# A change to a kernel

A Trainium2 kernel in raw Bass. Each change is traced through the code before it is run; then its result is given, and at the end why.

## The inputs

From the reference program:

~~~python
kernel_name = 'mk_xattn_ffn_d1_seqx_r4_72a2ea'
~~~

The reference program's inputs, by name, type and shape:

~~~text
x: float32 [32, 128, 256]
ctx_1024: float32 [32, 128, 256]
L0_xattn_igate_kernel: float32 [768, 4]
L0_xattn_igate_bias: float32 [4]
L0_xattn_fgate_kernel: float32 [768, 4]
L0_xattn_fgate_bias: float32 [4]
L0_xattn_outnorm_scale: float32 [256]
L0_ffn_router_w: float32 [8, 256]
L0_ffn_w1: float32 [8, 256, 1024]
L0_ffn_w2: float32 [8, 1024, 256]
~~~

## The kernel

This version passes the check below. Parts that the changes do not touch are left out, as marked.

~~~python
from contextlib import ExitStack
import numpy as np
import concourse.bass as bass
from concourse import mybir
ALU = mybir.AluOpType
ACT = mybir.ActivationFunctionType
AX = mybir.AxisListType
F32, F16, BF16 = mybir.dt.float32, mybir.dt.float16, mybir.dt.bfloat16
I32, U8 = mybir.dt.int32, mybir.dt.uint8
P = 128
NB, S, D = 32, 128, 256
NH, DH = 4, 64
NE, HID = 8, 1024
G = 4
NG = NB // G
NT = NB * S
CK = D // P
# ... lines 18 to 25 left out
LAST = NG - 1
SLOTS = 8
TABLE = PER * (TILES // PER + 1)
XR, XT, HR, YO, RW = 3, 2, 3, 3, 6
# ... lines 30 to 35 left out
STEADY = 3
# ... lines 37 to 57 left out
def after(eng, sem, value):
    if value <= 0:
        return
    eng.wait_ge(sem, value)
def tile_of(step, slot):
    return PER * (step - STEADY) + slot
def build(nc, x, ctx_n, ctx_t, gate_w_in, gate_b_in, gamma, rw_t, w1, w2, cf, cb, pad_rows, out):
    with ExitStack() as stack:
# ... lines 66 to 113 left out
        mm_ = sb("mm", [P, G, NH])
# ... lines 115 to 179 left out
        VB = [A2, A0, A1, A2]
        QB = [A2, A0]
        TB = [A1, A2]
        def router_rows(g):
            return rT_early if g < STEADY else rT_late
        def turn_bank(g, h):
            return HB[h] if g < STEADY + 2 else QB[h]
        def decay_bank(g):
            return YB if g < STEADY + 1 else A0
        def max_bank(g):
            return YB[:, 2 * P:3 * P] if g < STEADY + 1 else A1[:, 0:P]
        def router_bank(g, h):
            return [XB, YB][h] if g < STEADY else TB[h]
        XP = XB[:, 0:CK * P]
        Y = YB[:, 0:D]
# ... lines 195 to 197 left out
        LG = SB[:, 96:96 + G * NE]
        RK = SB[:, 128:128 + G * NE]
# ... lines 200 to 208 left out
        s_wh = sem("weights_high")
        s_wl = sem("weights_low")
        s_x = sem("x_loaded")
        s_xa = sem("x_again_loaded")
        s_k = [sem(f"keys_loaded{p}") for p in range(2)]
        s_c = sem("ctx_loaded")
        s_bn1 = sem("x_stats")
        s_mv1 = sem("x_mean_var")
        s_ve1 = sem("x_var_eps")
        s_rs1 = sem("x_rstd")
        s_nm1 = sem("x_shift")
# ... lines 220 to 222 left out
        s_gt = sem("gates_summed")
        s_gb = sem("gates_biased")
# ... lines 225 to 229 left out
        s_csb = sem("gate_cumsum_copied")
# ... lines 231 to 262 left out
        s_lgc = sem("logits_copied")
# ... lines 264 to 297 left out
        def group(g):
            return g if 0 <= g < NG else None
        def steps(step):
            for t in range(STEADY, NG + 1):
                step(t, group(t), group(t + 1), group(t + 2), group(t - 1))
        def slots(t):
            return range(SLOTS if t < NG else TILES - PER * (NG - STEADY) + 2)
# ... lines 305 to 312 left out
        def _(sp):
# ... lines 314 to 320 left out
            def load_k(g):
                after(sp, s_kq, 2 * (g - 1))
                sp.dma_start(kT[g % 2][:, :, :, :], ctx_t[:, G * g:G * (g + 1)]).then_inc(s_k[g % 2], 16)
# ... lines 324 to 400 left out
                            sp.wait_ge(s_pr, 1)
                            for e in range(NE):
                                pad_rows_of(e)
                        load_rows(i + 2)
                    if j == 0 and f is not None:
                        load_k(f)
                    if j == 1 and w is not None:
                        load_x_again(w)
                    if j == 3 and f is not None:
                        load_c(m + 1)
                    if j == 4 and w is not None:
                        store_x1(w)
            steps(step)
            sp.wait_ge(s_oa, 16 * TILES)
            sp.wait_ge(s_x1o, 16 * NG)
        @block.tensor
        def _(pe):
            pe.wait_ge(s_cst, N_CST)
            pe.wait_ge(s_gws, 1)
            def turn(g, h):
                if h == 0:
                    pe.wait_ge(s_xn, g + 1)
                if g < STEADY + 2:
                    after(pe, s_qk, 2 * (g - 1) + h + 1)
                elif h == 0:
                    after(pe, s_u, 4 * (g - 1))
                    after(pe, s_sq, 4 * (g - 1))
                    after(pe, s_qk, 2 * g - 1)
                else:
                    after(pe, s_scan, g)
                    after(pe, s_lA, g)
                    after(pe, s_qk, 2 * g)
                for b2 in range(2):
                    for j in range(CK):
# ... lines 435 to 451 stand in the diff
                after(pe, s_sa, g - 1)
                after(pe, s_tb, NL * (g - 3) + 1)
                pe.matmul(CS, tri, lf[:, :, :], start=True, stop=True).then_inc(s_csp, 1)
            def decay_turn(g):
                pe.wait_ge(s_ax, g + 1)
                if g < STEADY + 1:
                    after(pe, s_mm, g)
                    after(pe, s_rTc, 2 * (g - 1))
                else:
                    after(pe, s_u, 4 * (g - 1) + 2)
                    after(pe, s_sq, 4 * (g - 1) + 2)
                    after(pe, s_qk, 2 * (g + 1))
                pe.transpose(decay_bank(g)[:, 0:P], at[:, :, :].rearrange("p b j -> p (b j)"), ident).then_inc(s_lt, 1)
            def max_turn(g):
                pe.wait_ge(s_scan, g + 1)
                if g < STEADY + 1:
                    pe.wait_ge(s_lA, g + 1)
                else:
                    after(pe, s_u, 4 * (g - 1) + 3)
                    after(pe, s_sq, 4 * (g - 1) + 3)
                pe.transpose(max_bank(g), ms[:, :], ident).then_inc(s_mt, 1)
            mask = cbf[:, B_MASK:B_MASK + P].unsqueeze(1).to_broadcast([P, NH, P])
            def logd(g, few):
                if few[0] == 0:
                    pe.wait_ge(s_lA, g + 1)
                    pe.wait_ge(s_rM, g + 1)
                    pe.wait_ge(s_mm, g + 1)
                    if g <= STEADY:
                        after(pe, s_u, 4 * g)
                        after(pe, s_sq, 4 * g)
                    else:
                        after(pe, s_rTc, 2 * g)
                        pe.wait_ge(s_qk, 2 * min(g + 2, NG))
                else:
                    pe.wait_ge(s_dt, 4 * g + 3)
                for b in few:
                    pe.matmul(DB[b][:, :].rearrange("p (h n) -> p h n", h=NH), cbf[:, B_IDENT:B_IDENT + P], mask,
                              start=True, stop=False)
                for b in few:
# ... lines 491 to 493 left out
            def scores(g, h):
# ... lines 495 to 497 left out
                for b2 in range(2):
                    b = 2 * h + b2
                    for hp in range(2):
                        for par in range(2):
                            rows_ = slice(DH * par, DH * par + DH)
                            o = KB[par][:, (2 * b2 + hp) * P:(2 * b2 + hp + 1) * P]
                            mm = pe.matmul(o, kT[g % 2][rows_, b, hp, :], qT[g % 2][rows_, b, hp, :],
                                           start=True, stop=True)
                mm.then_inc(s_kq, 1)
            def values(g, b):
                pe.wait_ge(s_ct, 4 * g + (4 if b else 2))
                if b == 0:
                    pe.wait_ge(s_vc, g + 1)
                    pe.wait_ge(s_dt, 4 * g + 4)
                if b == 3:
                    pe.wait_ge(s_u, 4 * g + 1)
                    pe.wait_ge(s_sq, 4 * g + 1)
                for h4 in range(NH):
                    c0 = (2 * (b % 2) + h4 // 2) * P
                    mm = pe.matmul(VB[b][:, h4 * (DH + 1):(h4 + 1) * (DH + 1)],
                                   ct[b // 2][:, h4 % 2, c0:c0 + P], vt[:, b, h4, :], start=True, stop=True)
                mm.then_inc(s_pv, 1)
            def router_turn(g, h):
                pe.wait_ge(s_xn2, 2 * g + h + 1)
                pe.wait_ge(s_u, 4 * g + 4)
                pe.wait_ge(s_sq, 4 * g + 4)
                if g < STEADY:
                    after(pe, s_rTc, 2 * (g - 1) + h + 1)
                    pe.wait_ge(s_mm, g + 2)
                elif h == 0:
                    pe.wait_ge(s_mm, min(g + 2, NG))
                else:
                    pe.wait_ge(s_qk, 2 * min(g + 3, NG) - 1)
                for b2 in range(2):
                    for j in range(CK):
                        mm = pe.transpose(router_bank(g, h)[:, (2 * b2 + j) * P:(2 * b2 + j + 1) * P],
                                          rowb[:, 2 * h + b2, j * P:(j + 1) * P], ident)
                mm.then_inc(s_rt, 1)
            def logits(g):
# ... lines 537 to 543 stand in the diff
                        mm = pe.matmul(LG[:, b * NE:(b + 1) * NE], router_rows(g)[:, b, j, :], rwT[:, j, :],
                                       start=(j == 0), stop=(j == CK - 1))
                mm.then_inc(s_lg, 1)
            def ranks(g):
                pe.wait_ge(s_msk, g + 1)
                pe.wait_ge(s_gb, min(g + 3, NG))
                q = msk[g % 2]
                pe.matmul(RK, tri_h, q[:, 1:G + 1, :], start=True, stop=False, skip_group_check=True)
                for n in range(G):
                    mm = pe.matmul(RK[:, n * NE:], ones_h, q[:, 0:G - n, :], start=False,
                                   stop=(n == G - 1), skip_group_check=True)
                mm.then_inc(s_rank, 1)
            def counts(g):
                pe.wait_ge(s_cum, g + 1)
                pe.matmul(CN, ones_h, msk[(g + 1) % 2][:, 0, :], start=True, stop=True).then_inc(s_cnt, 1)
            def tile_turn(i):
                if i == 0:
                    pe.wait_ge(s_rTc, 2 * STEADY)
                pe.wait_ge(s_xr[i % XR], 16 * (i // XR + 1))
                after(pe, s_xth, i)
                after(pe, s_xtc, i)
                for j in range(CK):
                    mm = pe.transpose(XP[:, j * P:(j + 1) * P], xrow[i % XR][:, j * P:(j + 1) * P], ident)
                mm.then_inc(s_xtp, 1)
            words = {}
            def expert(i):
                if i // PER not in words:
                    words[i // PER] = pe.value_load(word[0:1, i // PER:i // PER + 1], min_val=0, max_val=8 ** PER - 1)
                return (words[i // PER] >> (3 * (i % PER))) & (NE - 1)
            experts = {}
            wbytes = wall[:, :, :].bitcast(U8).rearrange("p e n -> p (e n)")
            def weights(i, at, n):
                return wbytes[:, bass.ds(experts[i] * EXPERT + 2 * at, 2 * n)].bitcast(F16)
            def hidden(i, a):
                if a == 0:
                    if i == 0:
                        pe.wait_ge(s_wl, 2 * NE)
                        pe.wait_ge(s_wh, 2 * NE)
                        pe.wait_ge(s_qk, 2 * (STEADY + 2))
                    if i % PER == 0:
                        pe.wait_ge(s_tab, 2 * (min(i // PER, LAST - 1) + 1))
                    experts[i] = pe.snap(expert(i), min_val=0, max_val=NE - 1)
                    pe.wait_ge(s_xth, i + 1)
                    pe.wait_ge(s_xtc, i + 1)
                after(pe, s_gf, 2 * (i - 1) + a + 1)
                after(pe, s_gh, 2 * (i - 1) + a + 1)
                for m4 in range(4):
                    m = 4 * a + m4
                    o = HB[a][:, m4 * P:(m4 + 1) * P]
                    for c in range(CK):
                        hi = weights(i, c * HID + m * P, P)
                        lo = weights(i, W1 + c * HID + m * P, P)
                        pe.matmul(o, hi, xT[i % XT][:, c, :], start=(c == 0), stop=False)
                        pe.matmul(o, hi, xT[i % XT][:, CK + c, :], start=False, stop=False)
                        mm = pe.matmul(o, lo, xT[i % XT][:, c, :], start=False, stop=(c == CK - 1))
                mm.then_inc(s_h, 1)
            def output(i, a):
                q = (2 * i + a) % HR
                pe.wait_ge(s_gh, 2 * i + a + 1)
                pe.wait_ge(s_glo, 2 * i + a + 1)
                if a == 0:
                    after(pe, s_yo, i)
                for m4 in range(4):
                    w = 2 * W1 + (4 * a + m4) * 2 * D
                    pe.matmul(YB[:, :], gh[q][:, m4, :], weights(i, w, 2 * D), start=(a == 0 and m4 == 0), stop=False)
                    mm = pe.matmul(Y, gl[q][:, m4, :], weights(i, w, D), start=False, stop=(a == 1 and m4 == 3))
                mm.then_inc(s_m2, 1)
            def attend(g):
                logd(g, (0, 1, 2))
                scores(g, 0)
                logd(g, (3,))
                scores(g, 1)
            def window(w):
# ... lines 617 to 646 stand in the diff
            cumsum(0)
            decay_turn(0)
            max_turn(0)
            pe.wait_ge(s_cbf, 16)
            attend(0)
            turn(1, 0)
            turn(1, 1)
            window(0)
            window(1)
            window(2)
            tile_turn(0)
            def step(t, w, m, f, r):
# ... lines 659 to 674 stand in the diff
                    if live(i - 1):
                        output(i - 1, 0)
                    if j == 0 and w is not None and not ahead:
                        scores(w, 1)
                    if j == 1 and m is not None:
                        cumsum(m)
                    if j == 2 and m is not None:
                        decay_turn(m)
                    if j == 3 and m is not None:
                        max_turn(m)
                    if j == 4 and f is not None:
                        turn(f, 0)
                        turn(f, 1)
                    if j == 5 and w is not None:
                        router_turn(w, 0)
# ... lines 690 to 698 stand in the diff
                        values(w, 2)
                    if live(i - 1):
                        output(i - 1, 1)
                    if j == 0 and w is not None:
# ... lines 703 to 708 stand in the diff
            act.preload_act_table_set("natural_log_exp_and_others")
            act.wait_ge(s_cst, N_CST)
            def x_norm(g, h):
                if h == 0:
                    act.wait_ge(s_nm1, g + 1)
                for b in range(2 * h, 2 * h + 2):
                    ins = act.activation(xin[:, b, :], xin[:, b, :], ACT.Identity, bias=nm1[:, b:b + 1],
                                         scale=rs1[:, b:b + 1])
                if h == 1:
                    ins.then_inc(s_xn, 1)
            def turned(g, h):
                act.wait_ge(s_tq, 2 * g + h + 1)
                if h == 0:
                    after(act, s_kq, 2 * (g - 1))
                    after(act, s_tb, NL * (g - 3))
                act.activation(qT[g % 2][:, 2 * h:2 * h + 2, :, :],
                               turn_bank(g, h)[:, :].rearrange("p (b j n) -> p b j n", b=2, j=CK), ACT.Copy
                               ).then_inc(s_qk, 1)
            def log_sigmoid(g):
                act.wait_ge(s_gb, g + 1)
                act.activation(ga[:, :, :], gsb[:, :, NH:2 * NH], ACT.Abs).then_inc(s_ga, 1)
                act.wait_ge(s_ga, g + 1)
                act.activation(ge[:, :, :], ga[:, :, :], ACT.Exp, scale=-1.0).then_inc(s_ge, 1)
                act.wait_ge(s_ge, g + 1)
                after(act, s_lf, g)
                act.activation(gl_[:, :, :], ge[:, :, :], ACT.Ln, bias=1.0).then_inc(s_gl, 1)
            def rows_left(g):
                act.wait_ge(s_scan, g + 1)
                after(act, s_d, 4 * g)
                act.activation(lA[:, :], decay_bank(g)[:, 0:P], ACT.Identity, bias=cst[:, C_LB:C_LB + 1],
                               scale=cst[:, C_LA:C_LA + 1]).then_inc(s_lA, 1)
            def floor(g):
                act.wait_ge(s_mm, g + 1)
                after(act, s_n, 5 * (g - 1) + 2)
                act.activation(en[:, :], mm_[:, :, :].rearrange("p b h -> p (b h)"), ACT.Exp, scale=-1.0
                               ).then_inc(s_en, 1)
            def decay(g, b):
# ... lines 746 to 749 left out
                if b == 2 and g > STEADY:
# ... lines 751 to 762 left out
            def weights_high(half):
                e = half // 2
                act.wait_ge(s_w[half], 16)
                after(act, s_wl, half)
                if half % 2 == 0:
                    act.activation(wall[:, e, 0:W1], first_stage(e), ACT.Copy, scale=WSCALE).then_inc(s_wh, 1)
                else:
                    act.activation(wall[:, e, 2 * W1:].rearrange("p (m k n) -> p m k n", m=MK, k=2)[:, :, 0, :],
                                   second_stage(e).rearrange("p (m n) -> p m n", m=MK), ACT.Copy, scale=WSCALE
                                   ).then_inc(s_wh, 1)
            def x1_norm(g, h):
                if h == 0:
                    act.wait_ge(s_nm2, g + 1)
                    after(act, s_sc, 16 * 2 * G * g)
                for b in range(2 * h, 2 * h + 2):
                    ins = act.activation(rowb[:, b, 0:D], xres[:, b, :], ACT.Identity, bias=nm2[:, b:b + 1],
                                         scale=rs2[:, b:b + 1])
                ins.then_inc(s_xn2, 1)
            def router_turned(g, h):
                act.wait_ge(s_rt, 2 * g + h + 1)
                if h == 0:
                    after(act, s_lg, g)
                    act.wait_ge(s_pv, 4 * g + 4)
                act.activation(router_rows(g)[:, 2 * h:2 * h + 2, :, :],
                               router_bank(g, h)[:, :].rearrange("p (b j n) -> p b j n", b=2, j=CK), ACT.Copy
                               ).then_inc(s_rTc, 1)
            def gelu(i, a):
                act.wait_ge(s_h, 2 * i + a + 1)
                after(act, s_glo, 2 * (i - 1) + a + 1)
                act.activation(gf[a], HB[a][:, :], ACT.Gelu, scale=1.0 / WSCALE).then_inc(s_gf, 1)
                after(act, s_m2, 2 * i + a + 1 - HR)
                act.activation(gh[(2 * i + a) % HR][:, :, :], HB[a][:, :].rearrange("p (m n) -> p m n", m=4), ACT.Gelu,
                               scale=1.0 / WSCALE).then_inc(s_gh, 1)
            def tile_high(i):
                act.wait_ge(s_xtp, i + 1)
                after(act, s_h, 2 * (i - XT) + 2)
                act.activation(xT[i % XT][:, 0:CK, :], XP.rearrange("p (j n) -> p j n", j=CK), ACT.Copy
                               ).then_inc(s_xth, 1)
            def weigh(i):
                act.wait_ge(s_m2, 2 * i + 2)
                act.wait_ge(s_cw, i + 1)
# ... lines 804 to 819 stand in the diff
                values(w, 3)
                if w == 0:
# ... lines 822 to 844 stand in the diff
            turned(0, 1)
            weights_high(0)
            log_sigmoid(0)
            rows_left(0)
            weights_high(1)
            floor(0)
            for b in range(G - 1):
                decay(0, b)
            weights_high(2)
            x_norm(1, 0)
            x_norm(1, 1)
            decay(0, G - 1)
            turned(1, 0)
            turned(1, 1)
            window(0)
            window(1)
            window(2)
            tile_high(0)
            def step(t, w, m, f, r):
                ahead = t == STEADY
                if w is not None and not ahead:
                    act.preload_act_table_set("natural_log_exp_and_others")
                    floor(w)
                    for b in range(G - 1):
                        decay(w, b)
                if m is not None:
                    log_sigmoid(m)
                if w is not None and not ahead:
                    decay(w, G - 1)
                if w is not None:
                    act.preload_act_table_set("gelu_and_others")
                for j in slots(t):
                    i = tile_of(t, j)
                    if live(i):
# ... lines 879 to 895 left out
                    if j == 3 and f is not None:
                        x_norm(f, 0)
                        x_norm(f, 1)
                    if j == 4 and f is not None:
                        turned(f, 0)
                        turned(f, 1)
# ... lines 902 to 909 left out
        def _(dve):
# ... lines 911 to 913 left out
            def x_stats(g):
                dve.wait_ge(s_x, 16 * (g + 1))
                for b in range(G):
                    dve.bn_stats(st1[:, b, :], xin[:, b, :]).then_inc(s_bn1, 1)
            def x_moments(g):
                after(dve, s_ve1, g)
                for b in range(G):
                    dve.wait_ge(s_bn1, G * g + b + 1)
                    dve.bn_aggr(mv1[:, b, :], st1[:, b, :]).then_inc(s_mv1, 1)
            def x_shift(g):
                dve.wait_ge(s_rs1, g + 1)
                after(dve, s_xn, g)
                dve.scalar_tensor_tensor(nm1[:, :], mv1[:, :, 0], -1.0, rs1[:, :], ALU.mult, ALU.mult
                                         ).then_inc(s_nm1, 1)
# ... lines 928 to 961 left out
            def weights_low(half):
                e = half // 2
                dve.wait_ge(s_wh, half + 1)
                if half % 2 == 0:
                    dve.scalar_tensor_tensor(wall[:, e, W1:2 * W1], first_stage(e), WSCALE, wall[:, e, 0:W1],
                                             ALU.mult, ALU.subtract).then_inc(s_wl, 1)
                else:
                    v = wall[:, e, 2 * W1:].rearrange("p (m k n) -> p m k n", m=MK, k=2)
                    dve.scalar_tensor_tensor(v[:, :, 1, :], second_stage(e).rearrange("p (m n) -> p m n", m=MK),
                                             WSCALE, v[:, :, 0, :], ALU.mult, ALU.subtract).then_inc(s_wl, 1)
            def gates_biased(g):
                dve.wait_ge(s_gt, g + 1)
                after(dve, s_lf, g)
                after(dve, s_ax, g)
                after(dve, s_ga, g)
                after(dve, s_vc, g)
                dve.tensor_tensor(gsb[:, :, :], SF.rearrange("p (b j) -> p b j", b=G), gate_b[:, :, :], ALU.add
                                  ).then_inc(s_gb, 1)
            def log_forget(g):
                dve.wait_ge(s_gb, g + 1)
# ... lines 982 to 985 left out
            def decay_in(g):
# ... lines 987 to 993 left out
                dve.tensor_copy(csb[:, :, :], cs).then_inc(s_csb, 1)
# ... lines 995 to 1007 left out
            def max_token(g):
                dve.wait_ge(s_mt, g + 1)
                dve.wait_ge(s_csb, g + 1)
# ... lines 1011 to 1013 left out
            def router(g, j):
                r = NR * g
                if j == 0:
                    dve.wait_ge(s_lg, g + 1)
                    dve.tensor_copy(lg[:, :, :], LG.rearrange("p (b e) -> p b e", b=G)).then_inc(s_lgc, 1)
                elif j == 1:
                    dve.wait_ge(s_lgc, g + 1)
# ... lines 1021 to 1058 left out
                elif j == 13:
                    dve.wait_ge(s_msk, g + 1)
                    after(dve, s_rank, g)
                    with nc.allow_low_precision(reason="counts under 2048 are exact in 16 bits"):
# ... lines 1063 to 1070 left out
            def meta(g, j):
                if j == 0:
                    dve.wait_ge(s_e21, g + 1)
                    dve.tensor_scalar(den[:, :], e21[:, :], 1.0, WSCALE, ALU.add, ALU.mult).then_inc(s_me, 1)
                elif j == 1:
                    dve.wait_ge(s_sa, g + 1)
                    after(dve, s_sc, 16 * 2 * G * g)
                    with nc.allow_low_precision(reason="one term of the sum is a whole number, the others are zero"):
                        dve.reduce_sum(slot[:, :, :], sa[:, :, :, :], AX.X).then_inc(s_slot, 1)
                elif j == 2:
                    dve.wait_ge(s_me, NM * g + 2)
                    dve.reciprocal(c1[:, :], den[:, :]).then_inc(s_me, 1)
                    dve.tensor_copy(rowb[:, :, D].bitcast(I32), cst[:, C_TOK + G * g:C_TOK + G * (g + 1)])
                    dve.tensor_copy(rowb[:, :, D + 3], km1[:, :])
                elif j == 3:
                    dve.wait_ge(s_me, NM * g + 3)
                    dve.tensor_tensor(rowb[:, :, D + 2], e21[:, :], c1[:, :], ALU.mult).then_inc(s_me, 1)
                elif j == 4:
                    dve.wait_ge(s_me, NM * g + 4)
                    dve.tensor_tensor(rowb[:, :, D + 1], c1[:, :], rowb[:, :, D + 2], ALU.subtract
                                      ).then_inc(s_meta, 1)
# ... lines 1092 to 1116 left out
            def list_step(s, j):
# ... lines 1118 to 1175 left out
                                  ALU.subtract).then_inc(s_glo, 1)
            def weigh(i):
                dve.wait_ge(s_yx, i + 1)
                after(dve, s_oa, 16 * (i - YO + 1))
                dve.scalar_tensor_tensor(yo[i % YO], Y, cw[i % RW][:, :], yx, ALU.mult, ALU.add
                                         ).then_inc(s_yo, 1)
            def tile_low(i):
                dve.wait_ge(s_xth, i + 1)
                dve.tensor_tensor(xT[i % XT][:, CK:2 * CK, :], XP.rearrange("p (j n) -> p j n", j=CK),
                                  xT[i % XT][:, 0:CK, :], ALU.subtract).then_inc(s_xtc, 1)
            def row_weights(i):
                k, o = i % XR, i % RW
                dve.wait_ge(s_xr[k], 16 * (i // XR + 1))
                after(dve, s_cw, i)
                dve.tensor_scalar(cw0[:, :], xrow[k][:, D + 3:D + 4], ekey[:, i:i + 1],
                                  xrow[k][:, D + 1:D + 2], ALU.is_equal, ALU.mult).then_inc(s_cw0, 1)
                dve.wait_ge(s_cw0, i + 1)
                after(dve, s_yo, i - RW + 1)
                after(dve, s_oa, 16 * (i - RW + 1))
                dve.tensor_copy(dst[o][:, :], xrow[k][:, D:D + 1].bitcast(I32))
                dve.tensor_tensor(cw[o][:, :], cw0[:, :], xrow[k][:, D + 2:D + 3], ALU.add).then_inc(s_cw, 1)
            dve.memset(at[:, :, :], 0.0)
            dve.memset(dn[:, :], 0.0)
            x_stats(0)
            dve.wait_ge(s_gw, 16)
            dve.tensor_tensor(gate_w[:, CK:2 * CK, :], gate_w[:, CK:2 * CK, :], gate_w[:, 2 * CK:3 * CK, :], ALU.add
                              ).then_inc(s_gws, 1)
            x_moments(0)
            x_shift(0)
            dve.wait_ge(s_cst, N_CST)
            dve.wait_ge(s_cbf, 16)
            dve.tensor_copy(msk[0][:, 0, :], base_h).then_inc(s_gws, 1)
            dve.wait_ge(s_gws, 2)
            def middle(g):
                cummax(g)
# ... lines 1211 to 1217 stand in the diff
                        list_step(w - 1, 0)
                    log_forget(w + 1)
# ... lines 1220 to 1241 stand in the diff
                head_gamma(w)
                scores(w + 1, 0, 0)
                scores(w + 1, 0, 1)
                residual(w)
                x1_stats(w)
                x1_moments(w)
# ... lines 1248 to 1261 stand in the diff
            decay_in(0)
            middle(0)
            weights_low(1)
            x_stats(1)
            x_moments(1)
            scores(0, 0, 0)
            scores(0, 0, 1)
            x_shift(1)
            weights_low(2)
            scores(0, 1, 0)
            scores(0, 1, 1)
            window(0)
            window(1)
            window(2)
            tile_low(0)
            row_weights(0)
            def step(t, w, m, f, r):
                listed = r is not None and r > 0
                if r is not None:
                    slots_of(r)
                    if listed:
                        list_step(r, 0)
                    for n in range(1, 5):
                        meta(r, n)
                for j in slots(t):
                    i = tile_of(t, j)
                    if j == 0 and w is not None and t > STEADY:
                        scores(w, 0, 0)
                        scores(w, 0, 1)
                    if live(i):
                        low(i, 0)
                    if j == 0 and m is not None:
                        log_forget(m)
                    if j == 0 and w is not None and t > STEADY:
                        scores(w, 1, 0)
                        scores(w, 1, 1)
                    if j == 1 and listed:
                        for n in range(1, 8):
                            list_step(r, n)
# ... lines 1301 to 1308 left out
                    if j == 3 and f is not None:
                        x_shift(f)
# ... lines 1311 to 1314 left out
                    if j == 2 and f is not None:
                        x_stats(f)
# ... lines 1317 to 1327 left out
                    if j == 1 and listed:
                        for n in range(8, 16):
                            list_step(r, n)
                    if j == 2 and m is not None:
                        cummax(m)
                    if j == 2 and f is not None:
                        x_moments(f)
# ... lines 1335 to 1347 left out
                    if j == 7 and f is not None:
                        gates_biased(f)
                    if j == 7 and w is not None:
                        meta(w, 0)
            steps(step)
        @block.gpsimd
        def _(pool):
# ... lines 1355 to 1358 left out
            def x_rstd(g):
                pool.wait_ge(s_mv1, G * (g + 1))
                pool.tensor_scalar(ve1[:, :], mv1[:, :, 1], EPS, None, ALU.add).then_inc(s_ve1, 1)
                pool.wait_ge(s_ve1, g + 1)
                after(pool, s_xn, g)
                after(pool, s_nm1, g)
                pool.tensor_tensor(rs1[:, :], ve1[:, :], mhalf[:, 0:G], ALU.pow).then_inc(s_rs1, 1)
# ... lines 1366 to 1368 left out
                pool.wait_ge(s_ve2, g + 1)
                after(pool, s_xn2, 2 * g)
                pool.tensor_tensor(rs2[:, :], ve2[:, :], mhalf[:, 0:G], ALU.pow).then_inc(s_rs2, 1)
            def centre(g):
                pool.wait_ge(s_gb, g + 1)
                pool.wait_ge(s_c, 16 * (g + 1))
                after(pool, s_pv, 4 * g)
                pool.tensor_tensor(vt[:, :, :, 0:DH], ctn[:, :, :].rearrange("p b (h d) -> p b h d", h=NH),
                                   gsb[:, :, 2 * NH:GC].unsqueeze(3).to_broadcast([P, G, NH, DH]),
                                   ALU.subtract).then_inc(s_vc, 1)
            def head_rstd(g):
                pool.wait_ge(s_n, 5 * g + 5)
                after(pool, s_hn, g)
                pool.tensor_tensor(hrs[:, :], hv[:, :], mhalf[:, :], ALU.pow).then_inc(s_hrs, 1)
            def router_exp(g):
                pool.wait_ge(s_d21, g + 1)
                after(pool, s_meta, g)
                pool.tensor_tensor(e21[:, :], euler[:, :], d21[:, :], ALU.pow).then_inc(s_e21, 1)
            def scatter(g, b):
                if b == 0:
                    pool.wait_ge(s_xn2, 2 * (g + 1))
                    pool.wait_ge(s_meta, g + 1)
                    pool.wait_ge(s_slot, g + 1)
                for k in range(2):
                    pool.indirect_dma_start(
                        out=rows[:, :], out_offset=bass.IndirectOffsetOnAxis(ap=slot[:, k, b:b + 1], axis=0),
                        in_=rowb[:, b, :], in_offset=None).then_inc(s_sc, 16)
            def add(i):
                if i % PER == 0:
                    pool.wait_ge(s_x1o, 16 * min(i // PER + 2, NG))
                pool.wait_ge(s_yo, i + 1)
                pool.wait_ge(s_cw, i + 1)
                after(pool, s_oa, 16 * i)
                pool.indirect_dma_start(
# ... lines 1403 to 1422 stand in the diff
            x_rstd(1)
            window(0)
            window(1)
            window(2)
            def step(t, w, m, f, r):
                for j in slots(t):
                    i = tile_of(t, j)
                    if j in (0, 1) and r is not None:
                        scatter(r, j)
                    if j == 1 and m is not None:
                        centre(m)
                    if j == 2 and w is not None:
                        head_rstd(w)
                    if j == 3 and f is not None:
                        x_rstd(f)
                    if j == 3 and r is not None:
                        scatter(r, j)
                    if j == 3 and w is not None:
                        x1_rstd(w)
                    if j == 2 and r is not None:
                        scatter(r, j)
                    if live(i - 2):
                        if i - 2 == PER * (LAST - 1):
                            pool.wait_ge(s_spare, 16 * 2)
                        add(i - 2)
                    if j == 7 and w is not None:
                        router_exp(w)
            steps(step)
            pool.wait_ge(s_oa, 16 * TILES)
def constants():
    part = np.arange(P)
    cf = np.zeros((P, C_F32), np.float32)
    cf[:, C_IDENT:C_IDENT + P] = np.eye(P)
    cf[:, C_TRI:C_TRI + P] = part[:, None] <= part[None]
# ... lines 1457 to 1484 left out
def laid_out(inputs):
    a = {n: np.asarray(v, np.float32) for n, v in inputs.items()}
    x, ctx = a["x"], a["ctx_1024"]
    gates = np.concatenate([a["L0_xattn_igate_kernel"], a["L0_xattn_fgate_kernel"]], 1)
    gw = np.zeros((3 * CK, P, GC), np.float32)
    gw[:, :, 0:2 * NH] = gates.reshape(3 * CK, P, 2 * NH)
# ... lines 1491 to 1522 left out
~~~

## The check

Each version is built for the chip and then run in the instruction-level simulator with its race detector on. The run must end, and the outputs must be finite and agree with the reference within bounds. A version can fail by a data race, a semaphore race, a deadlock, NaN or inf, wrong values, a read of memory that it has not written, or a refusal by the build. The simulator fills memory that was never written with NaN and refuses most reads of bytes that still belong to an earlier tile.

## Change 1, to the kernel above

~~~diff
--- before.py
+++ after.py
@@ -435,17 +435,19 @@
                         mm = pe.transpose(turn_bank(g, h)[:, (2 * b2 + j) * P:(2 * b2 + j + 1) * P],
                                           xin[:, 2 * h + b2, j * P:(j + 1) * P], ident)
                 mm.then_inc(s_tq, 1)
-            def gates(g):
-                pe.wait_ge(s_k[g % 2], 16 * (g // 2 + 1))
-                after(pe, s_lgc, g - 1)
-                after(pe, s_csb, g)
-                for b in range(G):
+            def gates(g, few=range(G)):
+                if few[0] == 0:
+                    pe.wait_ge(s_k[g % 2], 16 * (g // 2 + 1))
+                    after(pe, s_lgc, max(0, g - 2) if g < STEADY + 2 else g - 1)
+                    after(pe, s_csb, g)
+                for b in few:
                     pe.wait_ge(s_qk, 2 * g + b // 2 + 1)
                     for j in range(2 * CK):
                         left = qT[g % 2][:, b, j, :] if j < CK else kT[g % 2][:, b, j - CK, :]
                         mm = pe.matmul(SF[:, b * GC:(b + 1) * GC], left, gate_w[:, j, :],
                                        start=(j == 0), stop=(j == 2 * CK - 1))
-                mm.then_inc(s_gt, 1)
+                if few[-1] == G - 1:
+                    mm.then_inc(s_gt, 1)
             def cumsum(g):
                 pe.wait_ge(s_lf, g + 1)
                 pe.wait_ge(s_gb, g + 1)
@@ -537,7 +539,7 @@
                 after(pe, s_tb, NL * (g - 2) + 1)
                 after(pe, s_sa, g)
                 pe.wait_ge(s_csb, min(g + 2, NG))
-                pe.wait_ge(s_gb, min(g + 2, NG))
+                pe.wait_ge(s_gb, g + 3 if g < STEADY else min(g + 2, NG))
                 for b in range(G):
                     pe.wait_ge(s_rTc, 2 * g + b // 2 + 1)
                     for j in range(CK):
@@ -617,30 +619,28 @@
                 values(w, 0)
                 values(w, 1)
                 if w > 0:
+                    ranks(w - 1)
+                    if w > 1:
+                        counts(w - 1)
+                    turn(w + 2, 0)
+                    turn(w + 2, 1)
                     cumsum(w + 1)
                 values(w, 2)
                 if w > 0:
                     decay_turn(w + 1)
                 values(w, 3)
-                if w > 0:
-                    max_turn(w + 1)
-                else:
+                if w == 0:
                     gates(1)
-                turn(w + 2, 0)
-                turn(w + 2, 1)
-                if w == 0:
+                    turn(2, 0)
+                    turn(2, 1)
                     cumsum(1)
                     decay_turn(1)
-                    max_turn(1)
+                max_turn(w + 1)
                 attend(w + 1)
+                gates(w + 2)
                 router_turn(w, 0)
                 router_turn(w, 1)
                 logits(w)
-                gates(w + 2)
-                if w < STEADY - 1:
-                    ranks(w)
-                    if w > 0:
-                        counts(w)
             turn(0, 0)
             turn(0, 1)
             gates(0)
@@ -659,16 +659,18 @@
                 ahead = t == STEADY
                 if w is not None and not ahead:
                     logd(w, (0, 1, 2))
-                if r is not None:
+                if r is not None and not ahead:
                     ranks(r)
-                    if r > 0:
-                        counts(r)
+                    counts(r)
                 for j in slots(t):
                     i = tile_of(t, j)
                     if live(i):
                         hidden(i, 0)
                     if live(i + 1):
                         tile_turn(i + 1)
+                    if j == 0 and ahead:
+                        ranks(r)
+                        counts(r)
                     if j == 0 and w is not None and not ahead:
                         scores(w, 0)
                         logd(w, (3,))
@@ -690,9 +692,11 @@
                     if j == 6 and w is not None:
                         logits(w)
                     if j == 7 and f is not None:
-                        gates(f)
+                        gates(f, (0, 1))
                     if live(i):
                         hidden(i, 1)
+                    if j == 7 and f is not None:
+                        gates(f, (2,))
                     if j == 0 and w is not None:
                         values(w, 0)
                         values(w, 1)
@@ -703,6 +707,8 @@
                         values(w, 3)
                     if j == 5 and w is not None:
                         router_turn(w, 1)
+                    if j == 7 and f is not None:
+                        gates(f, (3,))
             steps(step)
         @block.scalar
         def _(act):
@@ -804,16 +810,14 @@
                 after(act, s_yo, i)
                 act.activation(yx, YX, ACT.Copy, scale=cw[i % RW][:, :]).then_inc(s_yx, 1)
             def window(w):
-                first = 3 + 4 * w
-                if w > 0:
-                    log_sigmoid(w + 1)
-                weights_high(first)
+                first = 4 + 4 * w
+                if w == 0:
+                    weights_high(3)
                 values(w, 0)
-                if w > 0:
-                    x_norm(w + 2, 0)
                 values(w, 1)
                 if w > 0:
-                    x_norm(w + 2, 1)
+                    turned(w + 2, 0)
+                    turned(w + 2, 1)
                 values(w, 2)
                 if w > 0:
                     rows_left(w + 1)
@@ -822,23 +826,26 @@
                     x_norm(2, 0)
                     x_norm(2, 1)
                     log_sigmoid(1)
-                weights_high(first + 1)
-                turned(w + 2, 0)
-                turned(w + 2, 1)
+                weights_high(first)
                 if w == 0:
+                    turned(2, 0)
+                    turned(2, 1)
                     rows_left(1)
                 floor(w + 1)
                 for b in range(G - 1):
                     decay(w + 1, b)
-                weights_high(first + 2)
+                weights_high(first + 1)
                 decay(w + 1, G - 1)
                 x1_norm(w, 0)
                 x1_norm(w, 1)
                 router_turned(w, 0)
                 router_turned(w, 1)
+                weights_high(first + 2)
+                if w < STEADY - 1:
+                    log_sigmoid(w + 2)
+                    x_norm(w + 3, 0)
+                    x_norm(w + 3, 1)
                 weights_high(first + 3)
-                if w == STEADY - 1:
-                    weights_high(first + 4)
             x_norm(0, 0)
             x_norm(0, 1)
             turned(0, 0)
@@ -1211,7 +1218,7 @@
                 rows_right(g)
                 max_token(g)
             def window(w):
-                first = 3 + 4 * w
+                first = 4 + 4 * w
                 if w > 0:
                     slots_of(w - 1)
                     if w > 1:
@@ -1220,22 +1227,20 @@
                     for n in range(1, 5):
                         meta(w - 1, n)
                     decay_in(w + 1)
-                x_stats(w + 2)
-                x_moments(w + 2)
-                weights_low(first)
-                x_shift(w + 2)
-                if w > 0:
+                    weights_low(first - 1)
                     middle(w + 1)
-                if w > 1:
-                    for n in range(1, 16):
-                        list_step(w - 1, n)
+                else:
+                    x_stats(2)
+                    x_moments(2)
+                    weights_low(3)
+                    x_shift(2)
                 for n in range(6):
                     head_var(w, n)
                 if w == 0:
                     gates_biased(1)
                     log_forget(1)
                     decay_in(1)
-                weights_low(first + 1)
+                weights_low(first)
                 if w == 0:
                     middle(1)
                 head_norm(w)
@@ -1248,14 +1253,22 @@
                 scores(w + 1, 1, 0)
                 scores(w + 1, 1, 1)
                 x1_shift(w)
+                weights_low(first + 1)
+                if w > 1:
+                    for n in range(1, 16):
+                        list_step(w - 1, n)
+                if w < STEADY - 1:
+                    x_stats(w + 3)
+                    x_moments(w + 3)
+                gates_biased(w + 2)
                 weights_low(first + 2)
+                if w < STEADY - 1:
+                    x_shift(w + 3)
                 for n in range(14):
                     router(w, n)
-                weights_low(first + 3)
+                meta(w, 0)
                 if w == STEADY - 1:
-                    weights_low(first + 4)
-                gates_biased(w + 2)
-                meta(w, 0)
+                    weights_low(first + 3)
             weights_low(0)
             gates_biased(0)
             log_forget(0)
@@ -1403,20 +1416,22 @@
                     out=out[:, :], out_offset=bass.IndirectOffsetOnAxis(ap=dst[i % RW][:, 0:1], axis=0),
                     in_=yo[i % YO], in_offset=None, compute_op=ALU.add).then_inc(s_oa, 16)
             def window(w):
-                if w > 0:
+                if w == 0:
+                    x_rstd(2)
+                else:
                     scatter(w - 1, 0)
-                x_rstd(w + 2)
-                if w > 0:
                     scatter(w - 1, 1)
                 head_rstd(w)
-                if w > 0:
+                if w == 0:
+                    centre(1)
+                else:
                     scatter(w - 1, 2)
                     scatter(w - 1, 3)
-                else:
-                    centre(1)
                 x1_rstd(w)
                 if w > 0:
                     centre(w + 1)
+                if w < STEADY - 1:
+                    x_rstd(w + 3)
                 router_exp(w)
             x_rstd(0)
             centre(0)
~~~

### Trace

1. Hunks in order.
- PE `gates(g, few)`: can be split by batch. The `s_lgc` wait becomes `max(0, g-2)` for g < 5. Writes SF in bank SB, one `s_gt` increment per group.
- PE `logits`: `s_gb` wait becomes g+3 for g < 3.
- PE `window`: `ranks`/`counts` of w-1 and `turn(w+2)` move up before `cumsum(w+1)`; `gates(w+2)` moves before the router turns.
- PE `step`: at t=3, `ranks`/`counts` go after the first `hidden` and `tile_turn`; `gates(f)` is split over slot 7.
- ACT `window`: `turned(w+2)` moves between `values(w,1)` and `values(w,2)` for w > 0. `log_sigmoid` and `x_norm` move to the end of the previous window. Weight indices shift by one.
- DVE `window`: `list_step(w-1, 1..15)` moves from after `middle(w+1)` to after `x1_shift(w)`. `x_stats`, `x_moments`, `x_shift` and `gates_biased` move; weight indices shift.
- Pool `window`: `x_rstd(w+3)` goes late, `x_rstd(2)` stays in window 0.

2. Weight halves. ACT before the windows does 0, 1, 2. Window 0 does 3, then first=4: 4, 5, 6, 7. Window 1: 8 to 11. Window 2: 12 to 15. That is 16 = 2*NE halves. DVE: 0, 1, 2; window 0 does 3, 4, 5, 6; window 1 (first=8) does first-1=7, then 8, 9, 10; window 2 does 11, 12, 13, 14 and finally first+3=15. Both lists ascend without a gap, so `s_wh >= half+1` and `s_wl >= half` name the right halves.

3. Groups of x. DVE statistics: 2 and 3 in window 0, 4 in window 1. Pool `x_rstd`: 2, 3 in window 0, 4 in window 1. ACT `x_norm`: 2, 3, then 4. Steps begin with f=5. `log_sigmoid`: 1 and 2 in window 0, 3 in window 1, 4 from `step` with m=4. Each group occurs once and in order. The SP window order is left out, so the load side cannot be traced line by line.

4. Does `gates(w+2)` overwrite SB data still being read? Window 2, g=4: `s_lgc >= 2` covers `logits(1)`, and `s_csb >= 4` covers `decay_in(3)`, which on DVE comes after `slots_of(1)` and `list_step(1, 0)`. `logits(2)` waits `s_gb >= 5`, so `gates_biased(4)` has finished reading SF. `ranks(2)` waits `s_gb >= 5` too. These readers are fenced by semaphores, not by queue order alone.

5. Can `gates_biased(w+2)` be reached before `logits(w)` needs it? On DVE it precedes `router(w, 0)`, and on PE `gates(w+2)` precedes `logits(w)`. For w=0, `s_gt >= 3`, `s_lf >= 2`, `s_ga >= 2`, `s_vc >= 2` come from `gates(2)`, `log_forget(1)`, `log_sigmoid(1)`, `centre(1)`, all earlier on their queues. No cycle among these in window 0.

6. PE `turn(w+2)` early, w=1, g=3: `s_xn >= 4` comes from `x_norm(3)` in ACT window 0. `s_qk >= 2*2+1` comes from `turned(2)` in window 0. `values(1,1)` before it waits `s_ct >= 8`, so the products of `scores(1)` have been consumed. PE reaches it.

7. ACT `turned(w+2)` early. Its waits at h == 0 are `after(act, s_kq, 2 * (g - 1))` and `after(act, s_tb, NL * (g - 3))`. For w=1, g=3: `s_kq >= 4`, given by `scores(1, ·)` in `attend(1)`; the `s_tb` value is 0 and `after` returns. Window 1 passes. For w=2, g=4: `s_kq >= 6`, given by `attend(2)`, and `s_tb >= NL`. The question is who supplies NL increments by then.

8. The numbering of `s_tb`. The first list is r=1, since `w > 1` guards it in windows and `r > 0` in steps. `cumsum(3)` waits `NL*(3-3)+1 = 1` and `logits(2)` waits `NL*(2-2)+1 = 1`: one increment from `list_step(1, 0)`, a group's remaining increments filling up to NL. In `step`, `turned(f)` at slot 4 waits `NL*(f-3) = NL*r`, after DVE has issued `list_step(r, 0..15)` by slot 1. So `s_tb >= NL` means all of list 1. The body of `list_step` and the value of NL are left out. With NL equal to 1 step 0 alone would satisfy it, but the distinct forms `NL*k` and `NL*k+1`, and NM and NR counting steps in `meta` and `router`, point to a per-step count.

9. DVE window 2 after the change: `slots_of(1)`, `list_step(1,0)`, `log_forget(3)`, `meta`, `decay_in(3)`, `weights_low(11)`, `middle(3)`, head work, `weights_low(12)`, `scores(3, 0, ·)`, residual and x1 work, `scores(3, 1, ·)`, `x1_shift(2)`, `weights_low(13)`, and only then `list_step(1, 1..15)`. Even ahead of the other work, `weights_low(12)` waits `s_wh >= 13`.

10. ACT supplies `s_wh = 13` by `weights_high(12)`, which in window 2 stands after `values(2,3)`, after `turned(4, 0)`. ACT sits in `turned(4, 0)` at `s_tb >= NL`. So ACT waits for list 1, DVE cannot reach steps 1 to 15 of it before `weights_low(12)`, and that needs ACT. `rows_left(3)` and `decay(3, ·)`, needed for the decay work and scores of group 3, stand behind the same ACT wait. No other engine issues `list_step`.

11. Was this order open before? The removed DVE lines ran `list_step(w-1, 1..15)` straight after `middle(w+1)`, and ACT ran `turned(w+2)` after `rows_left(w+1)`, so the list could finish before ACT asked. Both movements together turn the wait round. `weights_low(11)` ahead of it is no help: it needs only `weights_high(11)` from window 1.

12. Remaining places. Split `gates(f)`: only `few[-1] == 3` increments `s_gt`, and calls (0,1), (2,), (3,) keep the order; the head waits run once. Ranks at t=3 still follow `s_msk >= 3` and `s_gb >= 5`, and `cumsum(4)` still waits `s_sa`. No fault was found there ranking above the cycle.

13. Forecast: window 2 stops with ACT in `turned(4, 0)` on `s_tb`, DVE no later than `weights_low(12)` on `s_wh`, and PE starved behind them. The cycle follows from program order, independent of timing; the only reservation is the unseen NL.

Verdict before the run: it deadlocks (chance of passing: 6 in 100).

### Result

The version deadlocked.

~~~text
DeadlockException: Deadlock detected!
simulate(): machine quiescent with 11 timeline(s) still parked — deadlock:
  Core 0: DVE waits for PE, PE waits for ACT, ACT waits for DVE.
  Core 0: DVE is stuck at I-16568 (EventSemaphore, just before kernel.py:1019): gate_max_transposed (Sem151) is 3 and must be >= 4. PE I-1852 (Matmult, kernel.py:474) would add 1, but PE is stuck at it; 4 more instructions would add to it.
  Core 0: PE is stuck at I-1852 (Matmult, kernel.py:474): gate_rows_left (Sem149) is 3 and must be >= 4. ACT I-14655 (Activation, kernel.py:744) would add 1, but comes 5 instructions after I-14647, where ACT is stuck; 4 more instructions would add to it.
  Core 0: ACT is stuck at I-14647 (Activation, kernel.py:730): list_steps (Sem191) is 1 and must be >= 18. DVE I-16624 (TensorTensor, kernel.py:1138) would add 1, but comes 33 instructions after I-16568, where DVE is stuck; 110 more instructions would add to it.
  Core 0: SP is stuck at I-112 (DMACopy, kernel.py:32
~~~

## Trying a fix

Step 10 found the cycle: ACT in `turned(4, 0)` has `list_steps` 1 of 18. DVE stops earlier than named there, in `max_token(3)`, whose `s_mt` needs PE's `s_lA`. List 1 must therefore precede `middle(3)`; its old place would not do. The SP line is cut.

~~~diff
--- before.py
+++ after.py
@@ -1229,4 +1229,7 @@
                     decay_in(w + 1)
                     weights_low(first - 1)
+                    if w > 1:
+                        for n in range(1, 16):
+                            list_step(w - 1, n)
                     middle(w + 1)
                 else:
@@ -1255,7 +1258,4 @@
                 x1_shift(w)
                 weights_low(first + 1)
-                if w > 1:
-                    for n in range(1, 16):
-                        list_step(w - 1, n)
                 if w < STEADY - 1:
                     x_stats(w + 3)
~~~

`weights_low(11)` needs only a half from window 1, so DVE can finish list 1 and release `turned(4, 0)`, then `rows_left(3)`, `max_turn(3)` and `middle(3)`. The steps also run a list before `cummax(m)`, which supports this order. The body of `list_step` is left out: a hidden wait or shared scratch could still fail, and so could a later fault in window 2 or at t = 3 that the run never reached. Chance of passing: 80 in 100.

The patched version passed the check.

The run confirms that finishing list 1 ahead of `middle(3)` frees `turned(4, 0)`, and that the left-out body of `list_step` allows this place; the patched version was not run on a chip. The fault is cured, and the late place of the list is given up. "List 1 must therefore precede `middle(3)`" holds only while `turned(4, 0)` stays ahead of `rows_left(3)`; restoring both old places is another mend, not run.

## Why change 1 failed

The deciding rule comes from code and message: each engine's stream stops at an unmet wait, and here no other engine supplies the missing increment. The Trainium skill on debugging hangs names unsatisfiable semaphore waits as a cause of hangs, so a chip would hang too (not run). Before the change `rows_left(w + 1)` stood ahead of `turned(w + 2, 0)`, and the list directly behind `middle(w + 1)`.

The trace in hindsight. The forecast of a deadlock was right. Steps 7, 9 and 10 decided it. DVE stopped earlier than `weights_low(12)`; the "no later than" of step 13 allows that.

Step 11 is false in "Both movements together turn the wait round". Either suffices. With the early turn alone, a list behind `middle(3)` waits for `rows_left(3)`, which stands behind `turned(4, 0)`. With the late list alone, the list stands behind `weights_low(13)`, and `weights_high(13)` comes after `turned(4, 0)` in ACT's queue even where the turn keeps its old place. The patched version keeps the early turn and moves the list ahead of `middle(3)`.

Step 1 is false in that `ranks` and `counts` of w-1 "move up": they stood at the end of window w-1 and now stand behind `values(w, 1)` of window w, so they come later in PE's queue. Of the blocks that step 1 says "move up", only `turn(w + 2)` does. The cycle does not rest on this.

Step 8 leaned on left-out lines. Its "per-step count" does not hold as one increment per call: NL is 18, while `list_step` is called 16 times per group. Its conclusion that NL is above 1 was right. The value 1 fits its single increment from `list_step(1, 0)`, and the threshold settles the reservation about NL.

To carry over. When a block with a semaphore wait moves earlier in one engine's queue, or the block that supplies its increment moves later in another, list everything now behind the wait and everything now ahead of the increment. Follow the waits of the second list through the other engines and see whether one of them leads back to the first list. Begin with the first trip where the threshold is above zero, here g = 4 in window 2, and check later trips wherever the order differs.
